# Three graph convolutions, two relational and one plain, over gathered edge rows

A Trainium2 kernel in raw Bass, and a series of changes to it. Each change is traced through the code, then its result is given.

The kernel makes three passes over the edges. In each pass GpSimd gathers source rows by indirect DMA into the 56 slots of `rows`, seven tiles to a group, two groups to a pair and four pairs to an iteration, while VectorE builds one-hot matrices `S`. PE multiplies rows by `S` into PSUM; in the relational passes ScalarE copies each group from the two `agg_ps` banks into `agg`, PE mixes it with the relation weights, and VectorE adds the result into a window of `acc`, while in the plain pass VectorE adds the PSUM sums directly. Chunks of finished nodes go through a tail that is interleaved with the iterations. Counting semaphores such as `landed`, `summed`, `agg_out`, `mixed` and `added` order the engines, and `over` separates the passes.

## The inputs

The reference program's inputs, by name, type and shape:

~~~text
x: float32 [12500, 128]
src: int32 [212500]
dst: int32 [212500]
edge_type_8: int32 [212500]
L0_gnn_w1: float32 [8, 128, 128]
L0_gnn_sl1: float32 [128, 128]
L0_gnn_b1: float32 [128]
L0_gnn_w2: float32 [8, 128, 128]
L0_gnn_sl2: float32 [128, 128]
L0_gnn_b2: float32 [128]
L1_gnn_W1: float32 [128, 128]
L1_gnn_b1: float32 [128]
L1_gnn_W2: float32 [128, 128]
L1_gnn_b2: float32 [128]
~~~

## The kernel

This version passes the check below. Parts that the changes do not touch are left out, as marked.

~~~python
import concourse.bass as bass
from concourse import mybir
from contextlib import ExitStack
F32 = mybir.dt.float32
I32 = mybir.dt.int32
BF16 = mybir.dt.bfloat16
U8 = mybir.dt.uint8
ALU = mybir.AluOpType
ACT = mybir.ActivationFunctionType
AX = mybir.AxisListType
P = 128
D = 128
N = 12500
E = 212500
NREL = 8
EPS = 1e-5
KG = 7
GN = 64
TN = 16
TK = TN * NREL
RING = 8
PAIR = 2
PR = RING // PAIR
PT = PAIR * KG
BUFS = 2
UN = RING * KG
TB = 119
NTB = 14
NT = TB * NTB
NG = NT // KG
IT = NG // RING
TILES = -(-E // P)
class Part:
    def __init__(self, at, tiles):
        self.at, self.tiles, self.groups = at, tiles, len(tiles)
        self.pairs = range(at, at + len(tiles) // PAIR)
    def of(self, h):
        return self.tiles[h - self.at * PAIR]
FULL = Part(0, [KG] * RING)
LEFT = Part(0, [min(KG, TILES - g * KG) for g in range(IT * RING, NG)])
LEFT_PARTS = [Part(0, LEFT.tiles[:PAIR]), Part(1, LEFT.tiles[PAIR:])]
ENDS = len(LEFT.pairs)
NGP = NG // PAIR
OFFS = 16
assert NT % KG == 0 and min(LEFT.tiles) > 0 and NG % PAIR == 0 and RING % PAIR == 0 and PR % BUFS == 0
assert LEFT.groups % PAIR == 0 and BUFS < ENDS < PR and PAIR == BUFS and PT <= OFFS
CH = 436
CB = 4
CP = CH // CB
LASTN = 256
LASTB = LASTN // P
HEAD = N - LASTN
LAG = 2
NCH = IT - LAG + 2
WIDE = HEAD - (NCH - 2) * CH
WIDEP = WIDE // CB
BANK = 512
NB = (NCH - 1) * CB + LASTB
NPAD = -(-N // P) * P
ACC = NPAD + GN
assert CH == CP * CB and CP <= WIDEP <= P and WIDE == WIDEP * CB and LASTN == LASTB * P
NODE_BITS = 5
NODES = 1 << NODE_BITS
COLS = GN // NODES + 1
SPOTS = COLS * NODES
DEG_COLS = NPAD // NODES
assert NPAD % NODES == 0
DEG_PARTS = 4
DEG_ROWS = DEG_COLS // DEG_PARTS
assert DEG_COLS % DEG_PARTS == 0 and DEG_ROWS <= P
SETS = 2
IOTA_BANK = 3
EARLY = [0, PT, PT + KG]
TURN = PR - 1
assert IT % SETS == 1 and PR == 4
assert LEFT_PARTS[1].at + len(LEFT_PARTS[1].pairs) == TURN and max(EARLY) <= PT + KG
class Chain:
    def __init__(self, eng, sem, base):
        self.eng, self.sem, self.base, self.n = eng, sem, base, 0
    def then(self, ins):
        ins.then_inc(self.sem, 1)
        self.n += 1
        self.eng.wait_ge(self.sem, self.base + self.n)
def gate(eng, passed):
    eng.sem_inc(passed, 1)
def bc_last(ap, n):
    return ap.unsqueeze(len(ap.shape)).broadcast_to([*ap.shape, n])
def build(nc, x, src, dst, rel, w1, sl1, b1, w2, sl2, b2, gw1, gb1, gw2, gb2, out):
    with ExitStack() as top:
        def sb(name, shape, dt=F32):
            return top.enter_context(nc.sbuf_tensor(name, shape, dt))
        def scratch(name, *shape):
            return nc.dram_tensor(name, shape, F32, kind="Internal").ap()
        x1_d, part_d, h_d = (scratch(n, N, D) for n in ("x1_d", "part_d", "h_d"))
        dinv_d = scratch("dinv_d", NPAD)
        c = Shared()
        c.W = [sb("w1s", [P, NREL, D]), sb("w2s", [P, NREL, D])]
        c.SL = [sb("sl1s", [P, D]), sb("sl2s", [P, D])]
        c.B = [sb("b1s", [P, 1]), sb("b2s", [P, 1])]
        c.GW = [sb("gw1s", [P, D]), sb("gw2s", [P, D])]
        c.GB = [sb("gb1s", [P, 1]), sb("gb2s", [P, D])]
        c.ident = sb("ident", [P, P])
        c.zeros_bf = sb("zeros_bf", [P, P], BF16)
        c.zeros = c.zeros_bf[:, 0:1].broadcast_to([P, BANK])
        c.one_bf = sb("one_bf", [P, 1], BF16)
        c.eps = sb("eps", [P, 1])
        c.src_i = sb("src_i", [P, NT + UN], I32)
        c.rows = sb("rows", [P, UN, D])
        c.idx = sb("idx", [P, SETS * UN], I32)
        c.node = sb("node", [P, NT])
        c.relf = sb("relf", [P, NT])
        c.lo_b = sb("lo_b", [P, NT])
        c.glo = sb("glo", [P, NG])
        c.key = sb("key", [P, NT])
        c.gs = sb("gs", [P, NG])
        c.off_i = sb("off_i", [1, NGP, OFFS], I32)
        c.gs_i = sb("gs_i", [1, RING + NG], I32)
        c.gs8 = sb("gs8", [1, NG])
        c.step_t, c.step_g, c.carry = sb("step_t", [P, 1]), sb("step_g", [P, 1]), sb("carry", [P, 1])
        c.found = sb("found", [NODES, DEG_COLS + COLS])
        c.deg = sb("deg", [DEG_ROWS, DEG_PARTS, NODES])
        c.dinv = sb("dinv", [P, NB])
        c.acc = sb("acc", [P, ACC])
        c.rounds_i = sb("rounds_i", [1, 2], I32)
        c.top = top
        c.passed = top.enter_context(nc.semaphore("passed"))
        c.over = top.enter_context(nc.semaphore("over"))
        c.psum = [top.enter_context(nc.psum_tensor(f"bank{i}", [P, BANK], F32)) for i in range(8)]
        c.iota = c.psum[IOTA_BANK][:, 0:TK]
# ... lines 130 to 176 left out
    def __init__(self, sync, scalar, gpsimd, tensor, vector):
        self.sync, self.scalar, self.gpsimd, self.tensor, self.vector = sync, scalar, gpsimd, tensor, vector
class Blocks:
    def __init__(self, nc, ctx):
        def sb(name, shape, dt=F32):
            return ctx.enter_context(nc.sbuf_tensor(f"b_{name}", shape, dt))
        self.spot = sb("spot", [P, NT])
        self.gs_low, self.gs_block, self.gb_i = sb("gs_low", [P, NG], I32), sb("gs_block", [P, NG]), sb("gb_i", [1, NG], I32)
class Early:
    BATCH = CB
    def __init__(self, nc, top, c):
        def sb(name, shape, dt=F32):
            return top.enter_context(nc.sbuf_tensor(f"e_{name}", shape, dt))
# ... lines 190 to 192 left out
        self.chunk_in, self.spread, self.hot, self.found, self.fixed = (
            top.enter_context(nc.semaphore(f"e_{n}")) for n in ("chunk_in", "spread", "hot", "found", "fixed"))
# ... lines 195 to 199 left out
    def prepare(self, dve, ch):
        ch.then(dve.tensor_copy(self.src[:, :], self.c.src_i[:, 0:max(EARLY)]))
        ch.then(dve.tensor_scalar(self.kept[:, :], self.src[:, :], float(HEAD), None, ALU.is_lt))
        ch.then(dve.tensor_scalar(self.idx[:, :], self.src[:, :], float(HEAD - 1), None, ALU.min))
    def of(self, g):
        tiles = range(EARLY[g.turns])
        return [tiles[t:t + self.BATCH] for t in tiles[::self.BATCH]], sum(-(-n // self.BATCH) for n in EARLY[:g.turns])
    def sync(self, sync, g):
        sync.dma_start(self.chunk, g.table[HEAD:N, :].rearrange("(p a) f -> p a f", a=LASTB)
                       ).then_inc(self.chunk_in, 16)
    def pe(self, pe, g):
        batches, before = self.of(g)
        def spread(b):
            if b >= 2:
                pe.wait_ge(self.hot, before + b - 1)
            for j, t in enumerate(batches[b]):
                mm = pe.matmul(self.spread_ps[b % 2][:, j * P:(j + 1) * P], self.src[:, t:t + 1].broadcast_to([P, P]),
                               self.c.ident[:, :], start=True, stop=True)
            mm.then_inc(self.spread, 1)
        for b in range(2):
            spread(b)
        pe.wait_ge(self.chunk_in, 16 * g.turns)
        for b, tiles in enumerate(batches):
# ... lines 223 to 225 left out
            for j in range(len(tiles)):
                for a in range(LASTB):
                    mm = pe.matmul(self.found_ps[b % 2][:, j * P:(j + 1) * P], self.hots[b % 2][:, a, j * P:(j + 1) * P],
                                   self.chunk[:, a, :], start=(a == 0), stop=(a == LASTB - 1))
            mm.then_inc(self.found, 1)
            if b + 2 < len(batches):
                spread(b + 2)
        pe.wait_ge(self.fixed, before + len(batches))
    def dve(self, dve, g):
        batches, before = self.of(g)
        def hot(b):
            n = len(batches[b]) * P
            dve.wait_ge(self.spread, before + b + 1)
            if b >= 2:
                dve.wait_ge(self.found, before + b - 1)
            for a in range(LASTB):
                ins = dve.tensor_scalar(self.hots[b % 2][:, a, 0:n], self.spread_ps[b % 2][:, 0:n],
                                        self.node[:, a:a + 1], None, ALU.is_equal)
            ins.then_inc(self.hot, 1)
        for b in range(2):
            hot(b)
        for b, tiles in enumerate(batches):
            dve.wait_ge(self.found, before + b + 1)
            for j, t in enumerate(tiles):
                if t % KG == 0 or j == 0:
                    dve.wait_ge(g.landed[t // KG], KG * 16)
                row = self.c.rows[:, g.place(t), :]
                ins = dve.scalar_tensor_tensor(row, row, self.kept[:, t:t + 1], self.found_ps[b % 2][:, j * P:(j + 1) * P],
                                               ALU.mult, ALU.add)
            ins.then_inc(self.fixed, 1)
            if b + 2 < len(batches):
                hot(b + 2)
    def zero(self, act, g, zeroed):
        batches, before = self.of(g)
        zero(act, self.c, self.c.acc[:, self.used:]).then_inc(zeroed, 1)
        act.wait_ge(self.fixed, before + len(batches))
        zero(act, self.c, self.c.acc[:, 0:self.used]).then_inc(zeroed, 1)
class Prologue:
    def __init__(self, nc, ctx, c, early, blocks, edges, loads):
        def sb(name, shape, dt=F32):
            return ctx.enter_context(nc.sbuf_tensor(f"p_{name}", shape, dt))
        def sem(name):
            return c.top.enter_context(nc.semaphore(f"p_{name}"))
# ... lines 269 to 288 left out
    CONSTS = 10
    BANKS = -(-NTB // 4)
    DST, SRC, REL = range(3)
    EARLY_BANK = 7
# ... lines 293 to 302 left out
    def sync(self, sync):
        sync.dma_start(self.early_i[:, :], self.edges[self.SRC][0:UN * P].rearrange("(p e) -> p e", e=P)
                       ).then_inc(self.early_in, 16)
        sync.wait_ge(self.padded, 3)
        self.load_edges(sync, self.DST)
        self.load_edges(sync, self.SRC)
        for to, of in self.loads:
            sync.dma_start(to[:], of).then_inc(self.weights_in, 16)
        sync.wait_ge(self.ready, 1)
# ... lines 312 to 323 left out
    def bank(self, m, half):
        return self.c.psum[4 * half + m], min(4, NTB - 4 * m)
# ... lines 326 to 367 left out
    def place(self, eng_copy, to, half, m):
        bank, n = self.bank(m, half)
        return eng_copy(to[:, 4 * m * TB:(4 * m + n) * TB], bank[:, 0:n * TB])
    def act(self, act):
# ... lines 372 to 384 left out
        act.wait_ge(self.consts, self.CONSTS)
        zero(act, c, c.found[:, :]).then_inc(self.zeroed, 1)
        act.wait_ge(self.tiles, 2)
        zero(act, c, c.acc[:, :]).then_inc(self.zeroed, 1)
        act.wait_ge(self.ready, 1)
    def dve(self, dve, t, g):
# ... lines 391 to 395 left out
        dve.wait_ge(self.early_turned, 1)
        dve.tensor_copy(c.idx[:, 0:UN], c.psum[self.EARLY_BANK][:, 0:UN]).then_inc(g.idx_ready, PR)
        for ap, value in ((c.zeros_bf[:, :], 0.0), (c.one_bf[:, :], 1.0), (c.eps[:, :], EPS),
                          (c.src_i[:, NT:], 0), (c.gs_i[:, 0:RING], 0),
# ... lines 400 to 466 left out
def by_group(a):
    return a[:, :].rearrange("p (g k) -> p g k", k=KG)
def zero(act, c, ap):
    return act.copy(ap, c.zeros_bf[0:ap.shape[0], 0:1].broadcast_to([*ap.shape]))
def window_columns(dve, c, ch, gs, start, t2):
# ... lines 472 to 513 left out
def window_steps(blocks):
    return 28 if blocks else 16
FAR = 1048576.0
# ... lines 517 to 524 left out
def last_two(q):
    m = q * NCH + (NCH - 2)
    return [Chunk(q, NCH - 2, m, 0, WIDEP, CB, HEAD - WIDE), Chunk(q, NCH - 1, m + 1, 1, P, LASTB, HEAD)]
# ... lines 528 to 540 left out
def nothing(*_):
    pass
def rounds_of(eng, c, which, most):
    return eng.value_load(c.rounds_i[0:1, which:which + 1], min_val=1, max_val=most)
def halves(part, h):
    tiles = part.of(h)
    return (tiles + 1) // 2 if part is not FULL and h >= (ENDS - 1) * PAIR else tiles
class Gathers:
    def __init__(self, nc, top, c, tag, table, which, turns, incs, then):
        def sem(name):
            return top.enter_context(nc.semaphore(f"{tag}_{name}"))
        self.c, self.table, self.which, self.incs = c, table, which, incs
        self.most = N // GN + 2 if which else 4 * (N // GN + 1) + 1
        self.turns, self.then = turns, then
        self.rests = (0,) if then is None else (0, PR // 2)
        self.landed = [sem(f"landed{h}") for h in range(RING + PAIR)]
        assert [s.num - self.landed[0].num for s in self.landed] == list(range(RING + PAIR))
        self.cleared = sem("cleared")
        self.idx_ready = sem("idx_ready")
        self.summed = sem("summed")
    def place(self, s):
        p, t = divmod(s, PT)
        return (p + self.turns * TURN) % PR * PT + t
    def start(self, pe):
        pe.sem_inc(self.summed, self.incs * PR)
    def pairs_summed(self, q, i, p):
        return q * (self.incs * NGP) + (i * (self.incs * PR) + self.incs * (p + 1))
    def hand_over(self, act, rounds):
        act.wait_ge(self.idx_ready, rounds * ((IT + 1) * PR) + PR)
        act.sem_inc(self.then.idx_ready, PR)
    def begin(self, eng):
        if self.turns:
            eng.wait_ge(self.c.over, self.turns)
            gate(eng, self.c.passed)
    def put(self, act, p, i):
        at = (i & 1) * UN + p * PT
        act.copy(self.c.idx[:, bass.ds(at, PT)], self.c.src_i[:, bass.ds(i * UN + p * PT, PT)]).then_inc(self.idx_ready, 1)
    def take(self, act, p, q, i):
        act.wait_ge(self.idx_ready, (q * (IT + 1) + i - 1) * PR + p + 1)
        act.wait_ge(self.summed, self.pairs_summed(q, i - 1, p))
        self.put(act, p, i)
    def again(self, act, q):
        act.wait_ge(self.summed, q * (self.incs * NGP) + self.incs * (NGP + PR))
        for p in range(PR):
            act.wait_ge(self.idx_ready, ((q + 1) * (IT + 1) - 1) * PR + p + 1)
            self.put(act, p, 0)
    def early(self, pool, rounds, stored):
        then, tiles = self.then, EARLY[self.then.turns]
        last, free = TURN, IT
        if tiles > PT:
            last, free = 0, IT + 1
        pool.wait_ge(self.summed, rounds * (self.incs * NGP) + self.incs * (free * PR + last + 1 - NGP))
        pool.wait_ge(stored, rounds * NCH)
        gate(pool, self.c.passed)
        for t in range(tiles):
            pool.indirect_dma_start(
                out=self.c.rows[:, then.place(t), :], out_offset=None, in_=then.table[0:HEAD, :],
                in_offset=bass.IndirectOffsetOnAxis(ap=self.c.early.idx[:, t:t + 1], axis=0)
            ).then_inc(then.landed[t // KG], 16)
    def breathe(self, pool, i, p):
        pool.wait_ge(self.landed[p * PAIR - 1 if p else RING - 1], (i + 1 if p else i) * (KG * 16))
        gate(pool, self.c.passed)
    def run(self, pool, ready, stored):
        def iteration(q, i, part, set_of, skip=0, first=False):
            at = set_of * UN
            for p in part.pairs:
                if (p + 1) * PT <= skip:
                    continue
                pool.wait_ge(self.idx_ready, (q * (IT + 1) + i) * PR + p + 1)
                pool.wait_ge(self.summed, self.pairs_summed(q, i, p))
                gate(pool, self.c.passed)
                if p > 0 if first else p in self.rests:
                    self.breathe(pool, i, p)
                for h in range(p * PAIR, (p + 1) * PAIR):
                    for k in range(part.of(h)):
                        s, slot = h * KG + k, h if k < halves(part, h) else RING + h % PAIR
                        if s < skip:
                            continue
                        pool.indirect_dma_start(
                            out=self.c.rows[:, self.place(s), :], out_offset=None, in_=self.table[:, :],
                            in_offset=bass.IndirectOffsetOnAxis(ap=self.c.idx[:, at + s:at + s + 1], axis=0)
                        ).then_inc(self.landed[slot], 16)
        def one_round(q, skip=0):
            iteration(q, 0, FULL, 0, skip, True)
            with pool.Fori(0, IT // SETS) as n:
                i = pool.snap(n * SETS)
                iteration(q, i + 1, FULL, 1)
                iteration(q, i + 2, FULL, 0)
            iteration(q, IT, LEFT, 1)
        self.begin(pool)
        pool.sem_inc(self.cleared, 1)
        one_round(0, EARLY[self.turns])
        if ready is not None:
            pool.wait_ge(ready, 1)
            gate(pool, self.c.passed)
        rounds = rounds_of(pool, self.c, self.which, self.most)
        with pool.If(rounds > 1):
            with pool.Fori(1, rounds) as q:
                pool.wait_ge(self.summed, q * (self.incs * NGP) + self.incs * PR)
                gate(pool, self.c.passed)
                landed = range(self.landed[0].num, self.landed[0].num + len(self.landed))
                pool.dma_reset(landed)
                pool.sem_clear(landed)
                pool.sem_inc(self.cleared, 1)
                one_round(q)
        pool.end_ifs()
        if self.then is not None:
            self.early(pool, rounds, stored)
    def wait_rows(self, pe, part, h, i, k):
        tiles, half = part.of(h), halves(part, h)
        if k == 0:
            pe.wait_ge(self.landed[h], (i * KG + half) * 16)
        elif k == half:
            pe.wait_ge(self.landed[RING + h % PAIR], (tiles - half) * 16)
def relational_sum(nc, ctx, c, tag, g, W, tail, prologue, early):
    def sb(name, shape, dt=F32):
        return ctx.enter_context(nc.sbuf_tensor(f"{tag}_{name}", shape, dt))
    def sem(name):
        return c.top.enter_context(nc.semaphore(f"{tag}_{name}"))
    most, summed = g.most, g.summed
    S = sb("S", [P, BUFS, PT, TK])
    agg = sb("agg", [P, RING, GN, NREL])
    t = [S[:, :, :, :].rearrange("p b k n -> p (b k n)")[:, 0:NT],
           agg[:, :, :, :].rearrange("p h n r -> p (h n r)")[:, 0:NT]]
    counts = prologue is not None
    hot = sb("hot", [P, BUFS, PT, SPOTS], BF16) if counts else None
    placed = sb("placed", [P, BUFS, PAIR, SPOTS], BF16) if counts else None
    hot_ready = sem("hot_ready")
    agg_out = sem("agg_out")
    mixed = sem("mixed")
    added = sem("added")
    cleaned = sem("cleaned")
    counted = sem("counted")
    tallied = sem("tallied")
    steps, table_steps = sem("steps"), sem("table_steps")
    zeroed, zeros = prologue.zeroed if prologue else sem("zeroed"), 2
    agg_ps, mix_ps, cnt_ps = c.psum[0:2], c.psum[2], c.psum[5][0:NODES, 0:PAIR * COLS]
    NIT = 1 + IT + ENDS
    blocks = prologue and prologue.blocks
    def sync(sync):
        g.begin(sync)
        if prologue:
            prologue.sync(sync)
        else:
            early.sync(sync, g)
        tail.start_sync(sync)
        chunks_by(sync, c, g, tail, rounds_of(sync, c, 0, most))
        sync.sem_inc(c.over, 1)
    def scalar(act):
        g.begin(act)
        if prologue:
            prologue.act(act)
        tail.start_act(act)
        if early:
            early.zero(act, g, zeroed)
        rounds = rounds_of(act, c, 0, most)
        with act.Fori(0, rounds) as q:
            act.wait_ge(hot_ready, q * NGP + 1)
            act.wait_ge(mixed, q * NIT + 1)
            gate(act, c.passed)
            zero(act, c, agg[:, :, :, :].rearrange("p h n r -> p (h n r)")).then_inc(cleaned, 1)
            def take_out(n, groups):
                for h in groups:
                    act.wait_ge(summed, n + (h + 1 + RING))
                    act.copy(agg[:, h, :, :], agg_ps[h % BUFS][:, :].rearrange("p (n r) -> p n r", r=NREL)
                             ).then_inc(agg_out, 1)
            def full(i, ch):
                n = act.snap(q * NG + i * RING)
                for p in range(PR):
                    g.take(act, p, q, i + 1)
                act.wait_ge(mixed, q * NIT + i + 2)
                take_out(n, range(2 * PAIR))
                if ch is not None:
                    tail.act_root(act, ch)
                take_out(n, range(2 * PAIR, RING))
# ... lines 716 to 722 left out
    def gpsimd(pool):
        if prologue:
            prologue.pool(pool)
        g.run(pool, prologue and prologue.ready, tail.stored)
    def tensor(pe):
# ... lines 728 to 736 left out
        with pe.Fori(0, rounds) as q:
# ... lines 738 to 740 left out
            gate(pe, c.passed)
            def mix(j, n, first, groups):
                pe.wait_ge(agg_out, n + BUFS)
                pe.wait_ge(added, q * NIT + j + 1)
                for r in range(NREL):
                    mm = pe.matmul(mix_ps[:, 0:groups * GN], W[:, r, :], agg[:, first:first + groups, :, r],
                                   start=(r == 0), stop=(r == NREL - 1))
                mm.then_inc(mixed, 1)
            def pair(i, part, n, np, p, between=None):
                pb = p % BUFS
                _, offs = nc.values_load_multi_w_load_instructions(
                    c.off_i[0:1, bass.ds(i * PR + p, 1), :], engines=bass.OrderedEngineSet([pe.engine]),
                    min_val=0, max_val=(GN - TN) * NREL, skip_runtime_bounds_check_because="clamped on the chip")
                for j in range(PAIR):
                    h = p * PAIR + j
                    if j == 1 and between is not None:
                        between()
                    pe.wait_ge(agg_out, n + (h + 1))
                    pe.matmul(agg_ps[j][:, :], c.zeros_bf[:, :], c.zeros, start=True, stop=False,
                              skip_group_check=True)
                    if j == 0:
                        pe.wait_ge(hot_ready, np + (p + 1))
                        if counts:
                            pe.wait_ge(tallied, np + (p + 1))
                            for of in range(PAIR):
                                for b in range(COLS):
                                    at = of * COLS + b
                                    mm = pe.matmul(cnt_ps[:, at:at + 1],
                                                   placed[:, pb, of, b * NODES:(b + 1) * NODES], c.one_bf[:, :],
                                                   start=True, stop=True)
                            mm.then_inc(counted, 1)
                    tiles = part.of(h)
                    for k in range(tiles):
                        g.wait_rows(pe, part, h, i, k)
                        mm = pe.matmul(agg_ps[j][:, bass.ds(offs[j * KG + k], TK)], c.rows[:, g.place(h * KG + k), :],
                                       S[:, pb, j * KG + k, :], start=False, stop=(k == tiles - 1),
                                       skip_group_check=True)
                    mm.then_inc(summed, 1)
            def full(i, ch):
                n, np = pe.snap(q * NG + i * RING), pe.snap(q * NGP + i * PR)
                if ch is not None:
                    tail.pe_a(pe, ch)
                pair(i, FULL, n, np, 0)
                if ch is not None:
                    tail.pe_b(pe, ch)
                mix(i, n, 0, RING)
                pair(i, FULL, n, np, 1)
                if ch is not None:
                    tail.pe_c(pe, ch)
                pair(i, FULL, n, np, 2)
                if ch is not None:
                    tail.pe_d(pe, ch)
                    pair(i, FULL, n, np, 3, lambda: tail.pe_e(pe, ch))
                    tail.pe_f(pe, ch)
                else:
                    pair(i, FULL, n, np, 3)
# ... lines 797 to 799 left out
                    mix(IT, n, 0, RING)
                else:
                    for p in part.pairs:
                        pair(IT, part, n, np, p)
                        mix(IT + 1 + p, n + (p + 1) * PAIR, p * PAIR, PAIR)
            by_pass(pe, q, full, left, tail.pe_early, tail.pe_late)
    def vector(dve):
        g.begin(dve)
        dve.sem_inc(added, 1)
        dve.sem_inc(agg_out, BUFS)
        dve.sem_inc(tallied, 1)
        if prologue:
            prologue.dve(dve, t, g)
        tail.start_dve(dve)
        if early:
            early.dve(dve, g)
        rounds = rounds_of(dve, c, 0, most)
        with dve.If(rounds > 1):
            dve.memset(c.step_t[:, :], 0.0).then_inc(table_steps, 1)
# ... lines 819 to 822 left out
        def one_hot(p, q, i, ch):
            b = p % BUFS
            at = bass.ds(i * UN + p * PT, PT)
            dve.wait_ge(summed, g.pairs_summed(q, i, p - BUFS + PR))
            if counts:
                ch.then(dve.tensor_tensor(hot[:, b, :, :], spots.unsqueeze(1).broadcast_to([P, PT, SPOTS]),
# ... lines 829 to 836 left out
        def ahead(part, p):
            return part is FULL or p + BUFS < ENDS
        def part_steps(part):
            adds = part.groups - 1 if part is FULL else len(part.pairs) * (PAIR - 1)
            return (len(part.pairs) + sum(ahead(part, p) for p in part.pairs) if counts else 0) + adds
# ... lines 842 to 844 left out
        with dve.Fori(0, rounds) as q:
# ... lines 846 to 850 left out
            for p in range(BUFS):
                one_hot(p, q, 0, ch)
            dve.wait_ge(zeroed, zeros)
            gate(dve, c.passed)
            def load(table, at, n, most):
# ... lines 856 to 859 left out
            def add(j, starts, ch):
                dve.wait_ge(mixed, q * NIT + j + 2)
                for w, start in enumerate(starts):
                    window = c.acc[:, bass.ds(start, GN)]
                    ins = dve.tensor_tensor(window, window, mix_ps[:, w * GN:(w + 1) * GN], ALU.add)
                    if w < len(starts) - 1:
                        ch.then(ins)
                ins.then_inc(added, 1)
                dve.wait_ge(added, q * NIT + j + 2)
            def pair(i, part, np, p, blocks_at, ch):
                if counts:
                    first = (p - part.at) * PAIR
                    dve.wait_ge(counted, np + (p + 1))
                    for j in range(PAIR):
                        window = c.found[:, bass.ds(blocks_at[first + j], COLS)]
                        ins = dve.tensor_tensor(window, window, cnt_ps[:, j * COLS:(j + 1) * COLS], ALU.add)
                        if j < PAIR - 1:
                            ch.then(ins)
                    ins.then_inc(tallied, 1)
                if ahead(part, p):
                    one_hot((p + BUFS) % PR, q, i + (p + BUFS) // PR, ch)
            def full(i, chunk):
                np = dve.snap(q * NGP + i * PR)
                ch = Chain(dve, steps, q * round_steps + (i * part_steps(FULL) + first_steps))
                blocks_at = load(blocks.gb_i, i * RING, RING, DEG_COLS) if counts else None
                if chunk is not None:
                    tail.dve_a(dve, chunk)
                pair(i, FULL, np, 0, blocks_at, ch)
                add(i, load(c.gs_i, i * RING, RING, NPAD), ch)
                if chunk is not None:
                    tail.dve_b(dve, chunk)
                pair(i, FULL, np, 1, blocks_at, ch)
                if chunk is not None:
                    tail.dve_c(dve, chunk)
                pair(i, FULL, np, 2, blocks_at, ch)
                if chunk is not None:
                    tail.dve_e(dve, chunk)
                pair(i, FULL, np, 3, blocks_at, ch)
                if chunk is not None:
                    tail.dve_g(dve, chunk)
                gate(dve, c.passed)
                assert ch.n == part_steps(FULL)
# ... lines 902 to 922 left out
def plain_sum(nc, ctx, c, g, tail, early):
    tag = "r3"
    def sb(name, shape, dt=F32):
        return ctx.enter_context(nc.sbuf_tensor(f"{tag}_{name}", shape, dt))
    def sem(name):
        return c.top.enter_context(nc.semaphore(f"{tag}_{name}"))
    most, summed = g.most, g.summed
    S = sb("S", [P, BUFS, PT, GN])
# ... lines 931 to 934 left out
    def sync(sync):
        g.begin(sync)
        early.sync(sync, g)
        tail.start_sync(sync)
        chunks_by(sync, c, g, tail, rounds_of(sync, c, 1, most))
# ... lines 940 to 944 left out
            def full(i, ch):
                for p in range(PR):
                    g.take(act, p, q, i + 1)
                if ch is not None:
                    tail.act_root(act, ch)
            by_pass(act, q, full, nothing, nothing, tail.act_root)
            g.again(act, q)
    def gpsimd(pool):
        g.run(pool, None, None)
    def tensor(pe):
# ... lines 955 to 958 left out
        with pe.Fori(0, rounds) as q:
            pe.wait_ge(g.cleared, q + 1)
            gate(pe, c.passed)
            def pair(i, part, np, p):
# ... lines 963 to 965 left out
                for j in range(PAIR):
                    h = p * PAIR + j
                    tiles = part.of(h)
                    for k in range(tiles):
                        g.wait_rows(pe, part, h, i, k)
                        mm = pe.matmul(sum_ps[b][:, j * GN:(j + 1) * GN], c.rows[:, g.place(h * KG + k), :],
                                       S[:, b, j * KG + k, :], start=(k == 0), stop=(k == tiles - 1))
                mm.then_inc(summed, 1)
            def full(i, ch):
                np = pe.snap(q * NGP + i * PR)
                for p in range(PR):
                    pair(i, FULL, np, p)
                    if p == 1 and ch is not None:
                        tail.pe_c(pe, ch)
# ... lines 980 to 985 left out
    def vector(dve):
# ... lines 987 to 993 left out
        def one_hot(p, q, i):
            dve.wait_ge(summed, g.pairs_summed(q, i, p - BUFS + PR))
            dve.tensor_tensor(
                S[:, p % BUFS, :, :], c.iota[:, 0:GN].unsqueeze(1).broadcast_to([P, PT, GN]),
                bc_last(c.key[:, bass.ds(i * UN + p * PT, PT)], GN), ALU.is_equal).then_inc(hot_ready, 1)
        per_table = 4
        with dve.Fori(0, rounds) as q:
# ... lines 1001 to 1015 left out
            def pair(i, part, np, p, starts, ch):
                dve.wait_ge(summed, np + (p + 1 + PR))
                for j, start in enumerate(starts):
                    window = c.acc[:, bass.ds(start, GN)]
                    ins = dve.tensor_tensor(window, window, sum_ps[p % BUFS][:, j * GN:(j + 1) * GN], ALU.add)
                    if j < PAIR - 1:
                        ch.then(ins)
                ins.then_inc(added, 1)
                dve.wait_ge(added, np + (p + 1 + BUFS))
                if part is FULL or p + BUFS < ENDS:
                    one_hot((p + BUFS) % PR, q, i + (p + BUFS) // PR)
            def full(i, chunk):
                np = dve.snap(q * NGP + i * PR)
                ch = Chain(dve, steps, np * (PAIR - 1))
                starts = load(i * RING, RING)
                for p in range(PR):
                    pair(i, FULL, np, p, starts[p * PAIR:(p + 1) * PAIR], ch)
                    if p == 0 and chunk is not None:
                        tail.dve_b(dve, chunk)
                    if p == 1 and chunk is not None:
                        tail.dve_c(dve, chunk)
                gate(dve, c.passed)
# ... lines 1038 to 1049 left out
def rows(table, ch):
    return table[ch.cols, :].rearrange("(p a) f -> p a f", a=ch.b)
def load_rows(eng, to, table, ch, landed):
    eng.dma_start(to[0:ch.p, :, :], rows(table, ch)).then_inc(landed, 16)
def rows_in(ch, tables=1):
    return (ch.i + 1) * (16 * tables)
def chunks_by(sync, c, g, tail, rounds):
    with sync.Fori(0, rounds) as q:
        def finish(ch):
            tail.store(sync, ch)
            tail.settle(sync, ch)
# ... lines 1061 to 1081 left out
def blocks(ap):
    return ap.rearrange("p (a f) -> p a f", f=D)
def every(ch, a):
    return slice(a, a + ch.b * (ch.p - 1) + 1, ch.b)
def turn_rows(pe, ch, to, of, ident):
    for a in range(ch.b):
        mm = pe.transpose(to[:, every(ch, a)], of[0:ch.p, a, :], ident[0:ch.p, 0:ch.p])
    return mm
def turn_nodes(pe, ch, to, of, ident):
    for a in range(ch.b):
        mm = pe.transpose(to[0:ch.p, a * P:(a + 1) * P], of[:, every(ch, a)], ident[:, :])
    return mm
def turn_within(pe, ch, to, of, ident):
    for a in range(ch.b):
        mm = pe.transpose(to[:, a * ch.p:(a + 1) * ch.p], of[0:ch.p, a, :], ident[0:ch.p, 0:ch.p])
    return mm
class Sets:
    def __init__(self, nc, c, ctx, tag):
        self.nc, self.c, self.ctx, self.tag = nc, c, ctx, tag
    def by_rows(self, name):
        return [self.sb(name + str(s), [P, b, D]) for s, b in enumerate((CB, LASTB))]
    def by_cols(self, name, parts=P):
        return [self.sb(name + str(s), [parts, b * P]) for s, b in enumerate((CB, LASTB))]
    def per_row(self, name, w):
        return [self.sb(name + str(s), [P, b, w]) for s, b in enumerate((CB, LASTB))]
    def sb(self, name, shape):
        return self.ctx.enter_context(self.nc.sbuf_tensor(f"{self.tag}_{name}", shape, F32))
    def sem(self, name):
        return self.c.top.enter_context(self.nc.semaphore(f"{self.tag}_{name}"))
    def sems(self, name):
        return [self.sem(f"{name}{s}") for s in range(2)]
class Tail1:
# ... lines 1114 to 1126 left out
    def start_sync(self, sync):
        sync.sem_inc(self.x_turned, 1)
        sync.sem_inc(self.stored, 1)
    def load_early(self, sync, ch):
        sync.wait_ge(self.x_turned, ch.free)
        load_rows(sync, self.xr[ch.s], self.x, ch, self.x_in[ch.s])
    def load_late(self, sync, ch):
        pass
    def store(self, sync, ch):
        sync.wait_ge(self.y_done, ch.m + 2)
        sync.dma_start(rows(self.x1_d, ch), self.yr[ch.s][0:ch.p, :, :]).then_inc(self.out, 16)
    def settle(self, sync, ch):
        sync.wait_ge(self.out, ch.m * 16 + 16)
        sync.sem_inc(self.stored, 1)
    def pe_a(self, pe, ch):
        pe.wait_ge(self.x_in[ch.s], rows_in(ch))
        turn_rows(pe, ch, self.PT[ch.s], self.xr[ch.s], self.c.ident).then_inc(self.x_turned, 1)
    def pe_b(self, pe, ch):
        pe.wait_ge(self.xT_done, ch.m + 1)
        pe.matmul(self.PS[ch.s][:, 0:ch.n], self.c.SL[0][:, :], self.xT[ch.s][:, 0:ch.n], start=True, stop=True
                  ).then_inc(self.selfed, 1)
    def pe_c(self, pe, ch):
        pe.wait_ge(self.pre_done, ch.m + 1)
        pe.wait_ge(self.y_done, ch.free)
        turn_nodes(pe, ch, self.PO[ch.s], self.pre[ch.s], self.c.ident).then_inc(self.y_turned, 1)
    def pe_d(self, pe, ch):
        pass
    def pe_e(self, pe, ch):
        pass
    def pe_f(self, pe, ch):
        pass
    def pe_early(self, pe, ch):
        self.pe_a(pe, ch)
        self.pe_b(pe, ch)
    def pe_late(self, pe, ch):
        self.pe_c(pe, ch)
    def act_root(self, act, ch):
        pass
    def start_act(self, act):
        pass
    def start_pe(self, pe):
        pass
    def start_dve(self, dve):
        dve.sem_inc(self.y_done, 1)
    def dve_a(self, dve, ch):
        dve.wait_ge(self.x_turned, ch.m + 2)
        dve.tensor_copy(self.xT[ch.s][:, 0:ch.n], self.PT[ch.s][:, 0:ch.n]).then_inc(self.xT_done, 1)
    def dve_b(self, dve, ch):
        dve.wait_ge(self.selfed, ch.m + 1)
# ... lines 1176 to 1182 left out
    def dve_e(self, dve, ch):
        pass
    def dve_g(self, dve, ch):
        pass
    def dve_late(self, dve, ch):
        self.dve_b(dve, ch)
        self.dve_c(dve, ch)
class Tail2:
# ... lines 1191 to 1228 left out
    def load_early(self, sync, ch):
        sync.wait_ge(self.x_turned, ch.free)
        load_rows(sync, self.x1r[ch.s], self.x1_d, ch, self.x1_in[ch.s])
    def load_late(self, sync, ch):
        sync.wait_ge(self.res_done, ch.free)
        load_rows(sync, self.xr[ch.s], self.x, ch, self.x_in[ch.s])
# ... lines 1235 to 1239 left out
    def settle(self, sync, ch):
        sync.wait_ge(self.out, ch.m * 32 + 32)
        sync.sem_inc(self.stored, 1)
    def pe_a(self, pe, ch):
        pe.wait_ge(self.x1_in[ch.s], rows_in(ch))
        turn_rows(pe, ch, self.PT[ch.s], self.x1r[ch.s], self.c.ident).then_inc(self.x_turned, 1)
    def pe_b(self, pe, ch):
        pe.wait_ge(self.xT_done, ch.m + 1)
        pe.matmul(self.PS[ch.s][:, 0:ch.n], self.c.SL[1][:, :], self.xT[ch.s][:, 0:ch.n], start=True, stop=True
                  ).then_inc(self.selfed, 1)
    def pe_c(self, pe, ch):
        pe.wait_ge(self.pre_done, ch.m + 1)
        pe.wait_ge(self.p_done, ch.free)
        turn_nodes(pe, ch, self.PO[ch.s], self.pre[ch.s], self.c.ident).then_inc(self.yzf_turned, 1)
    def pe_d(self, pe, ch):
        pe.wait_ge(self.z_done, ch.m + 1)
        turn_within(pe, ch, self.PZ[ch.s], self.zr[ch.s], self.c.ident).then_inc(self.yzf_turned, 1)
    def pe_e(self, pe, ch):
        pe.wait_ge(self.zf_copied, ch.m * 2 + 1)
        pe.matmul(self.PF[ch.s][:, 0:ch.n], self.c.GW[0][:, :], self.zT[ch.s][:, 0:ch.n], start=True, stop=True
                  ).then_inc(self.fv_mm, 1)
    def pe_f(self, pe, ch):
        c = self.c
        pe.wait_ge(self.zf_copied, ch.m * 2 + 2)
        for a in range(ch.b):
            mm = pe.transpose(self.PH[ch.s][0:ch.p, a * P:(a + 1) * P], self.fT[ch.s][:, a * ch.p:(a + 1) * ch.p],
                              c.ident[:, :])
        mm.then_inc(self.yzf_turned, 1)
        for a in range(ch.b):
            mm = pe.matmul(self.PV[ch.s][0:ch.p, a * D:(a + 1) * D], self.fT[ch.s][:, a * ch.p:(a + 1) * ch.p],
                           c.GW[1][:, :], start=True, stop=True)
        mm.then_inc(self.fv_mm, 1)
    def pe_early(self, pe, ch):
        self.pe_a(pe, ch)
        self.pe_b(pe, ch)
# ... lines 1275 to 1277 left out
        self.pe_e(pe, ch)
        self.pe_f(pe, ch)
    def act_root(self, act, ch):
        act.wait_ge(self.var_done, ch.m + 1)
        act.activation(self.sd[ch.s][0:ch.p, :, :], self.mv[ch.s][0:ch.p, :, 1:2], ACT.Sqrt,
                       bias=self.c.eps[0:ch.p, 0:1]).then_inc(self.sd_done, 1)
    def start_pe(self, pe):
        c = self.c
        for b in range(DEG_PARTS):
            mm = pe.transpose(self.PD[:, b * NODES:(b + 1) * NODES], c.found[:, b * DEG_ROWS:(b + 1) * DEG_ROWS],
                              c.ident[0:NODES, 0:NODES])
        mm.then_inc(self.degs_turned, 1)
    def start_act(self, act):
        act.wait_ge(self.degs, 1)
        act.activation(self.c.deg[:, :, :], self.c.deg[:, :, :], ACT.Sqrt).then_inc(self.roots, 1)
    def start_dve(self, dve):
        dve.sem_inc(self.p_done, 1)
        dve.wait_ge(self.degs_turned, 1)
        dve.tensor_scalar(self.c.deg[:, :, :], self.PD.rearrange("p (b i) -> p b i", i=NODES), 1.0, None, ALU.max
                          ).then_inc(self.degs, 1)
        dve.wait_ge(self.roots, 1)
        dve.reciprocal(self.c.deg[:, :, :], self.c.deg[:, :, :]).then_inc(self.degs, 1)
    def dve_a(self, dve, ch):
        dve.wait_ge(self.x_turned, ch.m + 2)
        dve.tensor_copy(self.xT[ch.s][:, 0:ch.n], self.PT[ch.s][:, 0:ch.n]).then_inc(self.xT_done, 1)
    def dve_b(self, dve, ch):
        c = self.c
# ... lines 1305 to 1345 left out
class Tail3:
# ... lines 1347 to 1357 left out
    def start_sync(self, sync):
        sync.sem_inc(self.r_done, 1)
        sync.sem_inc(self.stored, 1)
    def load_early(self, sync, ch):
        pass
    def load_late(self, sync, ch):
        sync.wait_ge(self.r_done, ch.free)
        load_rows(sync, self.pr[ch.s], self.part_d, ch, self.in_[ch.s])
    def store(self, sync, ch):
        sync.wait_ge(self.o_done, ch.m + 1)
        sync.dma_start(rows(self.result, ch), self.o[ch.s][0:ch.p, :, :]).then_inc(self.out, 16)
    def settle(self, sync, ch):
        sync.wait_ge(self.out, ch.m * 16 + 16)
        sync.sem_inc(self.stored, 1)
    def pe_c(self, pe, ch):
# ... lines 1373 to 1375 left out
        for a in range(ch.b):
            mm = pe.matmul(self.PV[ch.s][0:ch.p, a * D:(a + 1) * D], self.aT[ch.s][:, every(ch, a)], c.GW[1][:, :],
                           start=True, stop=True)
        mm.then_inc(self.v_mm, 1)
    def act_root(self, act, ch):
        act.wait_ge(self.var_done, ch.m + 1)
        act.activation(self.sd[ch.s][0:ch.p, :, :], self.mv[ch.s][0:ch.p, :, 1:2], ACT.Sqrt,
                       bias=self.c.eps[0:ch.p, 0:1]).then_inc(self.sd_done, 1)
    def start_dve(self, dve):
        pass
    def dve_b(self, dve, ch):
        dve.tensor_copy(self.aT[ch.s][:, 0:ch.n], self.c.acc[:, ch.cols]).then_inc(self.aT_done, 1)
# ... lines 1388 to 1405 left out
    def dve_late(self, dve, ch):
        self.dve_b(dve, ch)
        self.dve_c(dve, ch)
def stats(dve, steps, passed, r, st, mv, ch):
    p = slice(0, ch.p)
    for a in range(ch.b):
# ... lines 1412 to 1422 left out
_INS = ['x', 'src', 'dst', 'edge_type_8', 'L0_gnn_w1', 'L0_gnn_sl1', 'L0_gnn_b1', 'L0_gnn_w2', 'L0_gnn_sl2',
        'L0_gnn_b2', 'L1_gnn_W1', 'L1_gnn_b1', 'L1_gnn_W2', 'L1_gnn_b2']
def kernel(**inputs):
# ... lines 1426 to 1431 left out
    for name in _INS:
        a = _np.ascontiguousarray(inputs[name])
        arrays[f"in_{name}_dram"] = a
        args.append(nc.dram_tensor(f"in_{name}_dram", a.shape, _mybir.dt.from_np(a.dtype), kind="ExternalInput").ap())
    o = nc.dram_tensor("out_0_dram", (N, D), _mybir.dt.float32, kind="ExternalOutput").ap()
# ... lines 1437 to 1440 left out
~~~

## The check

Each version is built for the chip and then run in the instruction-level simulator with its race detector on. The run must end, and the outputs must be finite and agree with the reference within bounds. A version can fail by a data race (a PSUM bank conflict among them), a semaphore race, a deadlock, NaN or inf, wrong values, a read of memory that it has not written, or a refusal by the build. The simulator fills memory that was never written with NaN and refuses most reads of bytes that still belong to an earlier tile.

## Change 1, to the kernel above

~~~diff
--- before.py
+++ after.py
@@ -117,7 +117,7 @@
         c.gs_i = sb("gs_i", [1, RING + NG], I32)
         c.gs8 = sb("gs8", [1, NG])
         c.step_t, c.step_g, c.carry = sb("step_t", [P, 1]), sb("step_g", [P, 1]), sb("carry", [P, 1])
-        c.found = sb("found", [NODES, DEG_COLS + COLS])
+        c.found = sb("found", [SPOTS, DEG_COLS + COLS])
         c.deg = sb("deg", [DEG_ROWS, DEG_PARTS, NODES])
         c.dinv = sb("dinv", [P, NB])
         c.acc = sb("acc", [P, ACC])
@@ -609,7 +609,7 @@
                 pool.wait_ge(self.idx_ready, (q * (IT + 1) + i) * PR + p + 1)
                 pool.wait_ge(self.summed, self.pairs_summed(q, i, p))
                 gate(pool, self.c.passed)
-                if p > 0 if first else p in self.rests:
+                if p in self.rests and not (p == 0 and first):
                     self.breathe(pool, i, p)
                 for h in range(p * PAIR, (p + 1) * PAIR):
                     for k in range(part.of(h)):
@@ -667,6 +667,7 @@
     placed = sb("placed", [P, BUFS, PAIR, SPOTS], BF16) if counts else None
     hot_ready = sem("hot_ready")
     agg_out = sem("agg_out")
+    taken = sem("taken")
     mixed = sem("mixed")
     added = sem("added")
     cleaned = sem("cleaned")
@@ -674,7 +675,7 @@
     tallied = sem("tallied")
     steps, table_steps = sem("steps"), sem("table_steps")
     zeroed, zeros = prologue.zeroed if prologue else sem("zeroed"), 2
-    agg_ps, mix_ps, cnt_ps = c.psum[0:2], c.psum[2], c.psum[5][0:NODES, 0:PAIR * COLS]
+    agg_ps, mix_ps, cnt_ps = c.psum[0:2], c.psum[2], c.psum[5][0:SPOTS, 0:PAIR]
     NIT = 1 + IT + ENDS
     blocks = prologue and prologue.blocks
     def sync(sync):
@@ -693,6 +694,8 @@
         tail.start_act(act)
         if early:
             early.zero(act, g, zeroed)
+        for b in range(BUFS):
+            zero(act, c, agg_ps[b][:, :]).then_inc(agg_out, 1)
         rounds = rounds_of(act, c, 0, most)
         with act.Fori(0, rounds) as q:
             act.wait_ge(hot_ready, q * NGP + 1)
@@ -703,7 +706,9 @@
                 for h in groups:
                     act.wait_ge(summed, n + (h + 1 + RING))
                     act.copy(agg[:, h, :, :], agg_ps[h % BUFS][:, :].rearrange("p (n r) -> p n r", r=NREL)
-                             ).then_inc(agg_out, 1)
+                             ).then_inc(taken, 1)
+                    act.wait_ge(taken, n + (h + 1))
+                    zero(act, c, agg_ps[h % BUFS][:, :]).then_inc(agg_out, 1)
             def full(i, ch):
                 n = act.snap(q * NG + i * RING)
                 for p in range(PR):
@@ -756,18 +761,13 @@
                     if j == 1 and between is not None:
                         between()
                     pe.wait_ge(agg_out, n + (h + 1))
-                    pe.matmul(agg_ps[j][:, :], c.zeros_bf[:, :], c.zeros, start=True, stop=False,
-                              skip_group_check=True)
                     if j == 0:
                         pe.wait_ge(hot_ready, np + (p + 1))
                         if counts:
                             pe.wait_ge(tallied, np + (p + 1))
                             for of in range(PAIR):
-                                for b in range(COLS):
-                                    at = of * COLS + b
-                                    mm = pe.matmul(cnt_ps[:, at:at + 1],
-                                                   placed[:, pb, of, b * NODES:(b + 1) * NODES], c.one_bf[:, :],
-                                                   start=True, stop=True)
+                                mm = pe.matmul(cnt_ps[:, of:of + 1], placed[:, pb, of, :], c.one_bf[:, :],
+                                               start=True, stop=True)
                             mm.then_inc(counted, 1)
                     tiles = part.of(h)
                     for k in range(tiles):
@@ -806,7 +806,6 @@
     def vector(dve):
         g.begin(dve)
         dve.sem_inc(added, 1)
-        dve.sem_inc(agg_out, BUFS)
         dve.sem_inc(tallied, 1)
         if prologue:
             prologue.dve(dve, t, g)
@@ -871,8 +870,8 @@
                     first = (p - part.at) * PAIR
                     dve.wait_ge(counted, np + (p + 1))
                     for j in range(PAIR):
-                        window = c.found[:, bass.ds(blocks_at[first + j], COLS)]
-                        ins = dve.tensor_tensor(window, window, cnt_ps[:, j * COLS:(j + 1) * COLS], ALU.add)
+                        window = c.found[:, bass.ds(blocks_at[first + j] + (COLS - 1), 1)]
+                        ins = dve.tensor_tensor(window, window, cnt_ps[:, j:j + 1], ALU.add)
                         if j < PAIR - 1:
                             ch.then(ins)
                     ins.then_inc(tallied, 1)
@@ -1284,8 +1283,10 @@
     def start_pe(self, pe):
         c = self.c
         for b in range(DEG_PARTS):
-            mm = pe.transpose(self.PD[:, b * NODES:(b + 1) * NODES], c.found[:, b * DEG_ROWS:(b + 1) * DEG_ROWS],
-                              c.ident[0:NODES, 0:NODES])
+            for o in range(COLS):
+                at = b * DEG_ROWS + COLS - 1 - o
+                mm = pe.matmul(self.PD[:, b * NODES:(b + 1) * NODES], c.found[:, at:at + DEG_ROWS],
+                               c.ident[0:SPOTS, o * NODES:(o + 1) * NODES], start=(o == 0), stop=(o == COLS - 1))
         mm.then_inc(self.degs_turned, 1)
     def start_act(self, act):
         act.wait_ge(self.degs, 1)
~~~

The change has ScalarE zero the `agg_ps` banks through `taken` and `agg_out` instead of a PE matmul, widens `found` to `SPOTS` partitions, and narrows when `breathe` runs in the first iteration. Two things are to be checked: whether `start=False` matmuls into `agg_ps` always add onto freshly zeroed banks, and whether `start_pe` sums the shifted `found` columns into each node's degree.

Two `zero(act, c, agg_ps[b][:, :]).then_inc(agg_out, 1)` bring `agg_out` to 2; VectorE's increment is gone. Per group ScalarE copies the bank, waits for `taken` at `n + (h + 1)`, which is that copy, then zeroes the bank and adds 1. PE's group g, counted from 0, awaits g + 1: two first zeros and g - 1 later ones, the last that of group g - 2, the bank's previous user. Its `start=False` matmuls add to 0 or overwrite it, and the Trainium skill's page "PSUM — Partial Sum Buffer" calls 0 the seed safe either way.

Let k be a group's first block; `COLS` is 3 and `NODES` 32. The deleted lines put spots 32o to 32o + 31 in column k + o; now they sit on their own partitions in column k + 2. Block B's share o is thus in column B + 2 - o. `at = b * DEG_ROWS + COLS - 1 - o` reads that column, the `c.ident` slice picks those partitions, and three accumulating matmuls sum the shares.

Where `breathe` remains at pair 2, `landed[3]` gets its 112 from group 3's seven gathers.

Verdict: it passes the check.

Result: the version passed the check.

## Change 2, to the kernel above

~~~diff
--- before.py
+++ after.py
@@ -117,6 +117,7 @@
         c.gs_i = sb("gs_i", [1, RING + NG], I32)
         c.gs8 = sb("gs8", [1, NG])
         c.step_t, c.step_g, c.carry = sb("step_t", [P, 1]), sb("step_g", [P, 1]), sb("carry", [P, 1])
+        c.pause = sb("pause", [P, PT, P])
         c.found = sb("found", [NODES, DEG_COLS + COLS])
         c.deg = sb("deg", [DEG_ROWS, DEG_PARTS, NODES])
         c.dinv = sb("dinv", [P, NB])
@@ -552,10 +553,11 @@
         self.c, self.table, self.which, self.incs = c, table, which, incs
         self.most = N // GN + 2 if which else 4 * (N // GN + 1) + 1
         self.turns, self.then = turns, then
-        self.rests = (0,) if then is None else (0, PR // 2)
+        self.rest = PAIR if then is None else 1
         self.landed = [sem(f"landed{h}") for h in range(RING + PAIR)]
         assert [s.num - self.landed[0].num for s in self.landed] == list(range(RING + PAIR))
         self.cleared = sem("cleared")
+        self.paused = sem("paused")
         self.idx_ready = sem("idx_ready")
         self.summed = sem("summed")
     def place(self, s):
@@ -597,21 +599,25 @@
                 out=self.c.rows[:, then.place(t), :], out_offset=None, in_=then.table[0:HEAD, :],
                 in_offset=bass.IndirectOffsetOnAxis(ap=self.c.early.idx[:, t:t + 1], axis=0)
             ).then_inc(then.landed[t // KG], 16)
-    def breathe(self, pool, i, p):
-        pool.wait_ge(self.landed[p * PAIR - 1 if p else RING - 1], (i + 1 if p else i) * (KG * 16))
-        gate(pool, self.c.passed)
     def run(self, pool, ready, stored):
-        def iteration(q, i, part, set_of, skip=0, first=False):
+        rest = self.rest
+        def iteration(q, i, part, set_of, skip=0):
             at = set_of * UN
             for p in part.pairs:
                 if (p + 1) * PT <= skip:
+                    pool.sem_inc(self.paused, PAIR // rest)
                     continue
                 pool.wait_ge(self.idx_ready, (q * (IT + 1) + i) * PR + p + 1)
                 pool.wait_ge(self.summed, self.pairs_summed(q, i, p))
                 gate(pool, self.c.passed)
-                if p > 0 if first else p in self.rests:
-                    self.breathe(pool, i, p)
                 for h in range(p * PAIR, (p + 1) * PAIR):
+                    if (h + 1) * KG <= skip:
+                        if h % rest == rest - 1:
+                            pool.sem_inc(self.paused, 1)
+                        continue
+                    if h % rest == 0:
+                        pool.wait_ge(self.paused, q * (NG // rest) + i * (RING // rest) + h // rest + 1)
+                        gate(pool, self.c.passed)
                     for k in range(part.of(h)):
                         s, slot = h * KG + k, h if k < halves(part, h) else RING + h % PAIR
                         if s < skip:
@@ -620,8 +626,11 @@
                             out=self.c.rows[:, self.place(s), :], out_offset=None, in_=self.table[:, :],
                             in_offset=bass.IndirectOffsetOnAxis(ap=self.c.idx[:, at + s:at + s + 1], axis=0)
                         ).then_inc(self.landed[slot], 16)
+                        ins = pool.memset(self.c.pause[:, s % PT, :], 0.0)
+                    if h % rest == rest - 1:
+                        ins.then_inc(self.paused, 1)
         def one_round(q, skip=0):
-            iteration(q, 0, FULL, 0, skip, True)
+            iteration(q, 0, FULL, 0, skip)
             with pool.Fori(0, IT // SETS) as n:
                 i = pool.snap(n * SETS)
                 iteration(q, i + 1, FULL, 1)
@@ -629,6 +638,7 @@
             iteration(q, IT, LEFT, 1)
         self.begin(pool)
         pool.sem_inc(self.cleared, 1)
+        pool.sem_inc(self.paused, 1)
         one_round(0, EARLY[self.turns])
         if ready is not None:
             pool.wait_ge(ready, 1)
@@ -644,6 +654,8 @@
                 pool.sem_inc(self.cleared, 1)
                 one_round(q)
         pool.end_ifs()
+        pool.wait_ge(self.paused, rounds * (NG // rest) + 1)
+        gate(pool, self.c.passed)
         if self.then is not None:
             self.early(pool, rounds, stored)
     def wait_rows(self, pe, part, h, i, k):
~~~

The change replaces `breathe` with GpSimd memsets of a new buffer `pause`, one per gather in `iteration`, counted by a new semaphore `paused` on which later gathers wait. Two things are to be checked: whether `paused` reaches every awaited count, including groups passed over by `skip`, and whether each rewrite of a `pause` slot is ordered after that slot's earlier memset.

`run` first adds 1 to `paused`. With `rest` 1, group h awaits 238q + 8i + h + 1 and each earlier group added 1; with `rest` 2, a pair awaits 119q + 4i + h // 2 + 1 and each earlier pair added 1. In the second pass `skip` is 14, so pair 0 adds 2, making the 3 that group 2 awaits. In the third it is 21: pair 0 adds 1 and group 3 adds 1, making the 3 that group 4 awaits. A round adds 29·8 + 6 = 238, or 119 pairs, so the closing wait is met too.

Slot `s % PT` returns one pair later. The increment rides on the last memset of a group or pair. Each Q7 core's queue is strict FIFO, and by the Trainium skill's "GPSIMD Engine Reference" an instruction completes only when all eight cores have, so that increment covers the memsets before it. A group's wait, or its pair's, therefore covers the slot's earlier write. Group 3 of the third pass has no wait on `paused`, but slots 7 to 13 were last written in an earlier pass, whose closing wait came first.

Verdict: it passes the check.

Result: the version passed the check.

## Change 3, to the kernel above

~~~diff
--- before.py
+++ after.py
@@ -609,7 +609,7 @@
                 pool.wait_ge(self.idx_ready, (q * (IT + 1) + i) * PR + p + 1)
                 pool.wait_ge(self.summed, self.pairs_summed(q, i, p))
                 gate(pool, self.c.passed)
-                if p > 0 if first else p in self.rests:
+                if p in self.rests and not (p == 0 and first):
                     self.breathe(pool, i, p)
                 for h in range(p * PAIR, (p + 1) * PAIR):
                     for k in range(part.of(h)):
~~~

The change makes the first iteration call `breathe` only at the pairs in `self.rests` other than pair 0, instead of at every pair after the first. Two things are to be checked: whether the gathers in flight at once stay within what the GpSimd DMA queue can hold, and whether each remaining wait on `landed` is met by gathers issued before it.

`rows` has `UN` = 56 slots, one gather each. Pair p of iteration i waits for `self.pairs_summed(q, i, p)`, which counts pair p of iteration i - 1, with `start` covering the first four pairs. Beyond that, PE adds to `summed` only after `wait_rows` has seen those rows land. At most four pairs, 56 gathers, are therefore in flight, with or without `breathe`. A gather takes 128 descriptors a side, one per 512-byte row, and 16 for completion: 56·144 = 8,064. A ring on 16 partitions of 16 KiB holds 16,384 of 16 bytes, so the queue does not overflow.

In the first iteration the passes with a successor keep one call, at pair 2. It awaits `landed[3]` at 112 = 7·16, and group 3's seven gathers belong to pair 1, which is issued before; the second pass skips only s below 14. The last pass has `self.rests` = (0,), so it makes no call there. Pair 0 of iteration 1 awaits `landed[7]` at 112, supplied by group 7 of iteration 0, also issued earlier. After each round's `sem_clear` the counts restart from 0, and every wait is met.

Verdict: it passes the check.

Result: the version passed the check.

## Change 4, on top of change 1

~~~diff
--- before.py
+++ after.py
@@ -101,7 +101,6 @@
         c.GB = [sb("gb1s", [P, 1]), sb("gb2s", [P, D])]
         c.ident = sb("ident", [P, P])
         c.zeros_bf = sb("zeros_bf", [P, P], BF16)
-        c.zeros = c.zeros_bf[:, 0:1].broadcast_to([P, BANK])
         c.one_bf = sb("one_bf", [P, 1], BF16)
         c.eps = sb("eps", [P, 1])
         c.src_i = sb("src_i", [P, NT + UN], I32)
@@ -806,6 +805,7 @@
     def vector(dve):
         g.begin(dve)
         dve.sem_inc(added, 1)
+        dve.sem_inc(agg_out, BUFS)
         dve.sem_inc(tallied, 1)
         if prologue:
             prologue.dve(dve, t, g)
~~~

The change deletes the broadcast view `c.zeros` and adds a VectorE increment of `agg_out` by `BUFS` at the start of `vector`. Two things are to be checked: whether no remaining code reads `c.zeros`, and whether each `agg_out` value that PE awaits still implies that the `agg_ps` bank has been copied out and zeroed.

The printed instruction that took `c.zeros` was PE's zeroing matmul ahead of a group's tiles, and the version it starts from no longer has it. `zero` forms its own view from `c.zeros_bf[0:ap.shape[0], 0:1]`, so the deleted name plays no part in what follows.

ScalarE's two opening zeros add 2 to `agg_out`, and `dve.sem_inc(agg_out, BUFS)` now adds another 2, making 4 before any group is taken out. PE's group g, counted from 0, awaits g + 1. From 2 that meant g - 1 groups copied and zeroed, including group g - 2 in the same bank; from 4 it means g - 3. Group 2 awaits 3 and so waits for no copy.

ScalarE's copy of group 0 waits for `mixed`, which PE adds just before pair 1. PE then starts group 2's `start=False` matmuls in `agg_ps[0]` while `act.copy(agg[:, h, :, :]` reads that bank, and nothing orders the two. They collide in bank 0, and group 2 can add onto group 0's unzeroed sums. The wait of `mix` on `n + BUFS` is short by two as well, but that first bites in iteration 1.

Verdict: it fails with a data race.

Result: the version failed with a data race.

~~~text
PsumBankConflict: PSUM bank conflict (core 0): Activation READ(bank0) and the earlier PE WRITE(bank0) both use PSUM bank 0, partitions 0-31, and nothing orders them: the earlier instruction is PE instruction #105 and engine Activation is only synchronized with PE instructions through #96. Two engines may not access one 2048-byte PSUM bank within the same 32-partition quadrant at the same time, reads included and whether or not their bytes overlap (here partitions 0-127 on PE and 0-127 on Activation): the bank is one single-ported RAM per partition and the hardware does not arbitrate. On trn2 the NEFF runs to completion and NRT reports TRAINIUM_NC_ERROR_TYPE_PSUM_COLLISION (NRT_EXEC_COMPLETED_WITH_ERR, code 1004), a colliding read can return corrupted data and a colliding Activation or DVE write is mostly dropped; measured for every pairing of a PE write, an Activation read or write and a DVE read or write in one block, clean across quadrants and across banks. Order the two with a semaphore wait, or put them on different banks. (neuron-cc's scheduler fences such pairs, in a pass concourse does not run; Tile serializes the accesses to each PSUM bank.)
[cut]
~~~

## Change 5, on top of change 3

~~~diff
--- before.py
+++ after.py
@@ -117,6 +117,7 @@
         c.gs_i = sb("gs_i", [1, RING + NG], I32)
         c.gs8 = sb("gs8", [1, NG])
         c.step_t, c.step_g, c.carry = sb("step_t", [P, 1]), sb("step_g", [P, 1]), sb("carry", [P, 1])
+        c.pause = sb("pause", [P, PT, P])
         c.found = sb("found", [NODES, DEG_COLS + COLS])
         c.deg = sb("deg", [DEG_ROWS, DEG_PARTS, NODES])
         c.dinv = sb("dinv", [P, NB])
@@ -620,6 +621,7 @@
                             out=self.c.rows[:, self.place(s), :], out_offset=None, in_=self.table[:, :],
                             in_offset=bass.IndirectOffsetOnAxis(ap=self.c.idx[:, at + s:at + s + 1], axis=0)
                         ).then_inc(self.landed[slot], 16)
+                        pool.memset(self.c.pause[:, s % PT, :], 0.0)
         def one_round(q, skip=0):
             iteration(q, 0, FULL, 0, skip, True)
             with pool.Fori(0, IT // SETS) as n:
~~~

The change allocates a buffer `pause` and has GpSimd clear one slot of it after each indirect gather in `iteration`. Two things are to be checked: whether `pause` fits in SBUF beside the other buffers, and whether each memset of a `pause` slot is ordered after the earlier memset of the same slot.

`pause` is `[P, PT, P]` in fp32, 14·128·4 = 7,168 bytes on each partition. The buffers printed in `build` come to about 135 KiB, against about 208 KiB usable, and size is not where this version breaks.

The slot is `s % PT`, with s = 7h + k. Pair 0 writes slots 0 to 13 at s = 0 to 13, and pair 1 writes slot 0 again at s = 14. `pool.memset(self.c.pause[:, s % PT, :], 0.0)` carries no increment. Before pair 1 of the first iteration `pool` waits only on `idx_ready`, counted by VectorE and ScalarE, and on `summed`, counted by PE; `self.rests` holds 0 and 2, so `breathe` is not called there. Neither wait shows that the memset at s = 0 has finished, and issuing a later GpSimd instruction does not show it either. The second write of slot 0 is unordered against the first, and the race detector refuses it.

Only the simulator's rule is broken: on a chip each Q7 core clears its own 16 partitions in FIFO order, and both memsets store 0.0.

Verdict: it fails with a data race.

Result: the version failed with a data race.

~~~text
RaceCondition: Single-core race (core 0)
WRITE(pause) without proper synchronization with prior op WRITE(pause) which is Pool instruction #12, but this WRITE is only synchronized with Pool instructions through #7.
Prior Instruction I-1588 :  PL Memset out=[dt.float32@pause_set:[[1792, 128], [1, 128]]] mode=Const constant=0 
Current Instruction I-1647 :  PL Memset out=[dt.float32@pause_set:[[1792, 128], [1, 128]]] mode=Const constant=0 
~~~

## Change 6, on top of change 1

~~~diff
--- before.py
+++ after.py
@@ -101,7 +101,6 @@
         c.GB = [sb("gb1s", [P, 1]), sb("gb2s", [P, D])]
         c.ident = sb("ident", [P, P])
         c.zeros_bf = sb("zeros_bf", [P, P], BF16)
-        c.zeros = c.zeros_bf[:, 0:1].broadcast_to([P, BANK])
         c.one_bf = sb("one_bf", [P, 1], BF16)
         c.eps = sb("eps", [P, 1])
         c.src_i = sb("src_i", [P, NT + UN], I32)
@@ -1284,9 +1283,10 @@
         c = self.c
         for b in range(DEG_PARTS):
             for o in range(COLS):
+                of = slice(o * NODES, (o + 1) * NODES)
                 at = b * DEG_ROWS + COLS - 1 - o
-                mm = pe.matmul(self.PD[:, b * NODES:(b + 1) * NODES], c.found[:, at:at + DEG_ROWS],
-                               c.ident[0:SPOTS, o * NODES:(o + 1) * NODES], start=(o == 0), stop=(o == COLS - 1))
+                mm = pe.matmul(self.PD[:, b * NODES:(b + 1) * NODES], c.found[of, at:at + DEG_ROWS], c.ident[of, of],
+                               start=(o == 0), stop=(o == COLS - 1))
         mm.then_inc(self.degs_turned, 1)
     def start_act(self, act):
         act.wait_ge(self.degs, 1)
~~~

The change deletes `c.zeros` and has `start_pe` multiply 32-partition slices of `c.found` by the matching diagonal blocks of `c.ident`, accumulating into `PD`. Two things are to be checked: whether matmuls whose operands start at different partitions accumulate properly into the same columns of `PD`, and whether no remaining code reads `c.zeros`.

`of` is partitions 0–31, 32–63 and 64–95 for o = 0, 1 and 2. Both operands, `c.found[of, at:at + DEG_ROWS]` and `c.ident[of, of]`, start there, so the three matmuls contract 32 rows each and sit in three different row tiles of the array. All three write the same 98 partitions and 32 columns of `self.PD`.

On paper the sum is right: o = 0 overwrites and the others add. But the Trainium skill's page "TensorE: Matmul & The Clock Gate" has matmuls in distinct row groups run concurrently, starting about 4 ns apart, and row tiles of one mode may not write one bank quadrant at the same time. Between o = 0 and o = 1 there is no wait; the only increment is `mm.then_inc(self.degs_turned, 1)` after the last matmul. So at b = 0 the second matmul collides with the first in the bank of `PD`. With 32 fp32 columns, above the 4 at which the chip raises the error, this is a hardware fault too.

The matmul that took `c.zeros` is gone from the version it starts from, and `zero` views `c.zeros_bf` itself.

Verdict: it fails with a data race.

Result: the version failed with a data race.

~~~text
PsumBankConflict: PSUM bank conflict (core 0): PE WRITE(bank7) and the earlier PE WRITE(bank7) both use PSUM bank 7, partitions 0-31, and nothing orders them: the earlier instruction is PE instruction #2493 and engine PE is only synchronized with PE instructions through #2492. PSUM collision: two Tensor Engine matmuls from different row tiles (stationary operands at SBUF partitions 0 and 32, tiling mode 32x128) write the same PSUM bank quadrant (partitions 0-97 and 0-97) without ordering. The PE array runs different row tiles of one tiling mode concurrently; on trn2 this is NRT error 1004 (PSUM_COLLISION) at 4 or more fp32 columns per matmul and silently wrong sums at 1-2 columns. Order the two with a semaphore wait, or put them on different banks. (neuron-cc's scheduler fences such pairs, in a pass concourse does not run; Tile serializes the accesses to each PSUM bank.)
[cut]
~~~

## Change 7, to the kernel above

~~~diff
--- before.py
+++ after.py
@@ -117,6 +117,7 @@
         c.gs_i = sb("gs_i", [1, RING + NG], I32)
         c.gs8 = sb("gs8", [1, NG])
         c.step_t, c.step_g, c.carry = sb("step_t", [P, 1]), sb("step_g", [P, 1]), sb("carry", [P, 1])
+        c.pause = sb("pause", [P, PT, P])
         c.found = sb("found", [NODES, DEG_COLS + COLS])
         c.deg = sb("deg", [DEG_ROWS, DEG_PARTS, NODES])
         c.dinv = sb("dinv", [P, NB])
@@ -620,6 +621,7 @@
                             out=self.c.rows[:, self.place(s), :], out_offset=None, in_=self.table[:, :],
                             in_offset=bass.IndirectOffsetOnAxis(ap=self.c.idx[:, at + s:at + s + 1], axis=0)
                         ).then_inc(self.landed[slot], 16)
+                        pool.memset(self.c.pause[:, s % PT, :], 0.0)
         def one_round(q, skip=0):
             iteration(q, 0, FULL, 0, skip, True)
             with pool.Fori(0, IT // SETS) as n:
~~~

The change allocates a buffer `pause` and adds a GpSimd memset of one of its `PT` slots after every indirect gather in `iteration`, leaving the calls of `breathe` as they are. Two things are to be checked: whether a slot's earlier memset is known to be complete when `pool` writes that slot of `pause` again, and whether SBUF has room for `pause`.

A gather's memset goes to slot `s % PT`, with s = 7h + k and `PT` 14, so slot 0 is written at s = 0 in pair 0 and again at s = 14 in pair 1. `pool.memset(self.c.pause[:, s % PT, :], 0.0)` has no increment. Between the two, the first iteration waits on `idx_ready`, counted by VectorE and ScalarE, on `summed`, counted by PE, and in `breathe` on `landed[1]` at 112.

That 112 is posted by the DMA engines as group 1's seven gathers land. Their descriptors come from a pair of Q7 cores, and consecutive Pool instructions are no barrier between the eight cores. No awaited semaphore covers that memset. The write at s = 14 is unordered against it, and the race detector stops at `pause`. On a chip each core rewrites its own 16 partitions in FIFO order with the same 0.0, so only the simulator's rule is broken.

`pause` takes 14·128·4 = 7,168 bytes a partition beside about 135 KiB printed in `build`; room is not what fails.

Verdict: it fails with a data race.

Result: the version failed with a data race.

~~~text
RaceCondition: Single-core race (core 0)
WRITE(pause) without proper synchronization with prior op WRITE(pause) which is Pool instruction #12, but this WRITE is only synchronized with Pool instructions through #7.
Prior Instruction I-1588 :  PL Memset out=[dt.float32@pause_set:[[1792, 128], [1, 128]]] mode=Const constant=0 
Current Instruction I-1649 :  PL Memset out=[dt.float32@pause_set:[[1792, 128], [1, 128]]] mode=Const constant=0 
~~~
